# A change to a kernel

A Trainium2 kernel in Tile. Each change is traced through the code before it is run; then its result is given, and at the end why.

## The inputs

From the reference program:

~~~python
kernel_name = 'mk_adaln_ffn_d1_seqx_r2_2e9d1d'
~~~

The reference program's inputs, by name, type and shape:

~~~text
x: float32 [8, 512, 2048]
itok_B_0_23: int32 [8]
L0_cond_W: float32 [2048, 2048]
L0_cond_b: float32 [2048]
L0_cond_lora_As: float32 [32, 2048, 16]
L0_cond_lora_Bs: float32 [32, 16, 2048]
L0_ffn_route_w: float32 [8, 2048]
L0_ffn_A: float32 [8, 16, 2048]
L0_ffn_Bw: float32 [8, 2048, 16]
~~~

## The kernel

This version passes the check below.

~~~python
from contextlib import ExitStack
import concourse.bass as bass
import concourse.tile as tile
from concourse import mybir
from concourse.bass import ds, ts
from concourse.masks import make_identity
from concourse._compat import with_exitstack
F32 = mybir.dt.float32
I32 = mybir.dt.int32
ALU = mybir.AluOpType
AX = mybir.AxisListType
COND_SCALING = 2.0
@with_exitstack
def kernel_body(
    ctx: ExitStack,
    tc: tile.TileContext,
    x: bass.AP,
    itok: bass.AP,
    w: bass.AP,
    bias: bass.AP,
    cond_a: bass.AP,
    cond_b: bass.AP,
    proj: bass.AP,
    ffn_b: bass.AP,
    out: bass.AP,
):
    nc = tc.nc
    P = 128
    Q = 32
    NQ = P // Q
    B, T, D = x.shape
    DO = w.shape[0]
    NP = proj.shape[1]
    ER = ffn_b.shape[0]
    E = NP - ER
    R = ER // E
    NJ = D // P
    NO = DO // P
    DQ = D // NQ
    U = 256
    UPB = T // U
    NU = B * UPB
    TPU = U // P
    NG = U // Q
    GJ = 4
    PH = P // 2
    HB = B // 2
    assert B * R == P and ER == P
    const = ctx.enter_context(tc.tile_pool(name="const", bufs=1))
    cpool = ctx.enter_context(tc.tile_pool(name="cpool", bufs=6))
    rpool = ctx.enter_context(tc.tile_pool(name="rpool", bufs=4))
    xpool = ctx.enter_context(tc.tile_pool(name="xpool", bufs=5))
    dpool = ctx.enter_context(tc.tile_pool(name="dpool", bufs=2))
    small = ctx.enter_context(tc.tile_pool(name="small", bufs=2))
    ps_s = ctx.enter_context(tc.tile_pool(name="ps_s", bufs=2, space=bass.MemoryType.PSUM))
    def chunked(copy, dst, src):
        copy(
            dst.rearrange("p j (i a) -> p j i a", a=Q),
            src.rearrange("p (i j a) -> p j i a", i=NQ, a=Q),
        )
    ctx.enter_context(tc.manual_schedule())
    it_i = const.tile([P, B], I32, name="it_i")
    nc.gpsimd.dma_start(out=it_i, in_=itok.to_broadcast([P, B]))
    pj = cpool.tile([P, NO, NP], F32, tag="c", name="pj")
    proj_v = proj.rearrange("(c p) e -> p c e", p=P)
    bias_sb = const.tile([P, NO], F32, name="bias_sb")
    fb = const.tile([P, NJ, P], F32, name="fb")
    w_tiles = []
    def load_w(oc):
        wt = rpool.tile([P, D], F32, tag="r", name=f"w_{oc}")
        nc.sync.dma_start(out=wt, in_=w[ts(oc, P), :])
        w_tiles.append(wt)
    units = [UPB * (b + h * HB) + k for b in range(HB) for h in range(2) for k in range(UPB)]
    x_tiles = {}
    def rows_of(dram, u):
        b, k = divmod(u, UPB)
        return dram[b, ts(k, U), :].rearrange("(g t) (i d) -> i t g d", t=Q, i=NQ)
    def load_x(u):
        xt = xpool.tile([P, NG, DQ], F32, tag="x", name=f"x_{u}")
        src = rows_of(x, u)
        for i, eng in ((0, nc.sync), (2, nc.scalar), (1, nc.sync), (3, nc.scalar)):
            eng.dma_start(out=xt[ts(i, Q)], in_=src[i])
        x_tiles[u] = xt
    nc.scalar.dma_start(out=pj[:, :2], in_=proj_v[:, :2])
    load_w(0)
    nc.scalar.dma_start(out=pj[:, 2:], in_=proj_v[:, 2:])
    nc.scalar.dma_start(out=bias_sb, in_=bias)
    for oc in range(1, 4):
        load_w(oc)
    ident = const.tile([P, P], F32, name="ident")
    make_identity(nc, ident)
    own_i = const.tile([P, B], I32, name="own_i")
    nc.gpsimd.iota(own_i, pattern=[[-R, B]], base=0, channel_multiplier=1)
    own = const.tile([P, B], F32, name="own")
    nc.vector.tensor_copy(own, own_i)
    ge0 = const.tile([P, B], F32, name="ge0")
    nc.vector.tensor_scalar(ge0, own, 0.0, None, ALU.is_ge)
    mask = const.tile([P, B], F32, name="mask")
    nc.vector.tensor_scalar(mask, own, float(R - 1), None, ALU.is_le)
    nc.vector.tensor_tensor(mask, mask, ge0, ALU.mult)
    rank_i = const.tile([P, E], I32, name="rank_i")
    nc.gpsimd.iota(rank_i, pattern=[[-1, E]], base=E, channel_multiplier=0)
    rank = const.tile([P, E], F32, name="rank")
    nc.vector.tensor_copy(rank, rank_i)
    it_f = const.tile([P, B], F32, name="it_f")
    nc.vector.tensor_scalar(it_f, it_i, float(R), None, ALU.mult)
    nc.vector.tensor_tensor(it_f, it_f, own, ALU.add)
    nc.vector.tensor_tensor(it_f, it_f, mask, ALU.mult)
    row_f = const.tile([P, 1], F32, name="row_f")
    nc.vector.tensor_reduce(row_f, it_f, AX.X, ALU.add)
    row_i = const.tile([P, 1], I32, name="row_i")
    nc.vector.tensor_copy(row_i, row_f)
    raw = [xpool.tile([P, 2, D], F32, tag="x", name=f"raw_{k}") for k in range(2)]
    ad_b = raw[0][:, 0, :]
    nc.gpsimd.indirect_dma_start(
        out=ad_b,
        out_offset=None,
        in_=cond_b,
        in_offset=bass.IndirectOffsetOnAxis(ap=row_i, axis=0),
    )
    ad_ar = raw[0][:, 1, :]
    nc.gpsimd.indirect_dma_start(
        out=ad_ar,
        out_offset=None,
        in_=cond_a,
        in_offset=bass.IndirectOffsetOnAxis(ap=row_i, axis=0),
    )
    ad_a = const.tile([P, NJ, P], F32, name="ad_a")
    chunked(nc.gpsimd.tensor_copy, ad_a, ad_ar)
    c_sb = cpool.tile([P, NJ, NP], F32, tag="c", name="c_sb")
    GRP = 512 // NP
    groups = [(j0, min(GRP, NJ - j0)) for j0 in range(0, NJ, GRP)]
    c0b = const.tile([P, NP], F32, name="c0b")
    gm = const.tile([P, B, NP], F32, name="gm")
    with tc.tile_pool(name="ps_c", bufs=len(groups), space=bass.MemoryType.PSUM) as ps_c:
        pcs = [
            ps_c.tile([P, GRP, NP], F32, tag="pc", name=f"pc_{j0}") for j0, n in groups
        ]
        def fold_w(oc):
            wv = dpool.tile([P, NJ, P], F32, tag="d", name=f"wv_{oc}")
            chunked(nc.scalar.copy, wv, w_tiles[oc])
            for pc, (j0, n) in zip(pcs, groups):
                for k in range(n):
                    nc.tensor.matmul(
                        pc[:, k, :],
                        wv[:, j0 + k, :],
                        pj[:, oc, :],
                        start=(oc == 0 and k == 0),
                        stop=(oc == NO - 1),
                        skip_group_check=True,
                    )
                if oc == NO - 1:
                    nc.scalar.copy(c_sb[:, j0 : j0 + n, :], pc[:, :n, :])
        def fold_bias():
            pb = ps_s.tile([1, NP], F32, tag="s", name="pb")
            for oc in range(NO):
                nc.tensor.matmul(
                    pb,
                    bias_sb[:, oc : oc + 1],
                    pj[:, oc, :],
                    start=(oc == 0),
                    stop=(oc == NO - 1),
                )
            c0 = const.tile([1, NP], F32, name="c0")
            nc.vector.tensor_copy(c0, pb)
            nc.gpsimd.partition_broadcast(c0b, c0)
        ad_bT = raw[1][:, 1, :].rearrange("p (c q) -> p c q", q=P)
        def turn_adapters(g):
            pt = ps_s.tile([P, 4, P], F32, tag="s", name=f"pbT_{g}")
            for k in range(4):
                nc.tensor.transpose(pt[:, k, :], ad_b[:, ts(4 * g + k, P)], ident)
            nc.scalar.copy(ad_bT[:, 4 * g : 4 * g + 4, :], pt)
        def project_adapters():
            pg = ps_s.tile([P, NP], F32, tag="s", name="pg")
            for oc in range(NO):
                nc.tensor.matmul(
                    pg,
                    ad_bT[:, oc, :],
                    pj[:, oc, :],
                    start=(oc == 0),
                    stop=(oc == NO - 1),
                )
            g_sb = const.tile([P, NP], F32, name="g_sb")
            nc.vector.tensor_copy(g_sb, pg)
            for b in range(B):
                nc.vector.tensor_scalar(
                    gm[:, b, :], g_sb, mask[:, b : b + 1], COND_SCALING, ALU.mult, ALU.mult
                )
        for oc in range(NO):
            fold_w(oc)
            if oc + 4 < NO:
                load_w(oc + 4)
            if oc == 2:
                fbr = raw[1][:, 0, :]
                nc.scalar.dma_start(out=fbr, in_=ffn_b)
                chunked(nc.gpsimd.tensor_copy, fb, fbr)
            if oc in (3, 6, 9):
                load_x(units[oc // 3 - 1])
            if oc == 7:
                fold_bias()
            if oc in (8, 9, 10, 11):
                turn_adapters(oc - 8)
            if oc == 12:
                project_adapters()
                load_x(units[3])
    ps_m = ctx.enter_context(tc.tile_pool(name="ps_m", bufs=2, space=bass.MemoryType.PSUM))
    ps_d = ctx.enter_context(tc.tile_pool(name="ps_d", bufs=2, space=bass.MemoryType.PSUM))
    m_tiles = {}
    def fold_adapters(b):
        pair = (b, b + HB)
        for bb in pair:
            m_tiles[bb] = cpool.tile([P, NJ, NP], F32, tag="c", name=f"m_{bb}")
        for j0, n in groups:
            pms = [
                ps_m.tile([P, GRP, NP], F32, tag="m", name=f"pm_{bb}_{j0}") for bb in pair
            ]
            for k in range(n):
                for h, bb in enumerate(pair):
                    nc.tensor.matmul(
                        pms[h][:, k, :],
                        ad_a[ts(h, PH), j0 + k, :],
                        gm[ts(h, PH), bb, :],
                        start=True,
                        stop=True,
                    )
            for h, bb in enumerate(pair):
                nc.vector.tensor_tensor(
                    m_tiles[bb][:, j0 : j0 + n, :],
                    c_sb[:, j0 : j0 + n, :],
                    pms[h][:, :n, :],
                    ALU.add,
                )
    xT_tiles = {}
    wh_tiles = {}
    whT_tiles = {}
    def turn_x(u, t):
        xT = rpool.tile([P, NJ, P], F32, tag="r", name=f"xT_{u}_{t}")
        nc.vector.transpose(
            xT.rearrange("p j (g t) -> p g j t", t=Q),
            x_tiles[u][:, ts(t, NQ), :].rearrange("p g (j a) -> p g j a", a=Q),
        )
        xT_tiles[u, t] = xT
    def heads(u, t):
        xT = xT_tiles.pop((u, t))
        m = m_tiles[u // UPB]
        ph = ps_s.tile([P, NP], F32, tag="s", name=f"ph_{u}_{t}")
        for j in range(NJ):
            nc.tensor.matmul(
                ph, xT[:, j, :], m[:, j, :], start=(j == 0), stop=(j == NJ - 1)
            )
        n = f"{u}_{t}"
        hl = small.tile([P, NP], F32, tag="hl", name=f"hl_{n}")
        nc.vector.tensor_tensor(hl, ph, c0b, ALU.add)
        top = small.tile([P, 1], F32, tag="top", name=f"top_{n}")
        nc.vector.tensor_reduce(top, hl[:, ER:NP], AX.X, ALU.max)
        key = small.tile([P, E], F32, tag="key", name=f"key_{n}")
        nc.vector.tensor_scalar(key, hl[:, ER:NP], top, None, ALU.is_equal)
        nc.vector.tensor_tensor(key, key, rank, ALU.mult)
        win = small.tile([P, 1], F32, tag="win", name=f"win_{n}")
        nc.vector.tensor_reduce(win, key, AX.X, ALU.max)
        rw = small.tile([P, E], F32, tag="rw", name=f"rw_{n}")
        nc.vector.tensor_scalar(rw, rank, win, top, ALU.is_equal, ALU.mult)
        wh = small.tile([P, ER], F32, tag="wh", name=f"wh_{n}")
        nc.vector.tensor_tensor(
            wh.rearrange("p (e r) -> p e r", r=R),
            hl[:, :ER].rearrange("p (e r) -> p e r", r=R),
            rw.unsqueeze(2).to_broadcast([P, E, R]),
            ALU.mult,
        )
        wh_tiles[u, t] = wh
    def turn_heads(u):
        pw = ps_s.tile([P, TPU, P], F32, tag="s", name=f"pw_{u}")
        for t in range(TPU):
            nc.tensor.transpose(pw[:, t, :], wh_tiles.pop((u, t)), ident)
        whT = small.tile([P, U], F32, tag="whT", name=f"whT_{u}")
        nc.scalar.copy(whT.rearrange("p (t q) -> p t q", q=P), pw)
        whT_tiles[u] = whT
    def delta(u, j0):
        pd = ps_d.tile([P, GJ, U], F32, tag="d", name=f"pd_{u}_{j0}")
        for k in range(GJ):
            nc.tensor.matmul(pd[:, k, :], fb[:, j0 + k, :], whT_tiles[u], start=True, stop=True)
        dl = dpool.tile([P, NG, GJ * Q], F32, tag="d", name=f"dl_{u}_{j0}")
        nc.vector.transpose(
            dl.rearrange("p g (k a) -> p k g a", a=Q),
            pd.rearrange("p k (g t) -> p k g t", t=Q),
        )
        xs = x_tiles[u][:, :, ds(j0 * Q, GJ * Q)]
        nc.gpsimd.tensor_tensor(xs, xs, dl, ALU.add)
    def store(u):
        xt = x_tiles.pop(u)
        dst = rows_of(out, u)
        for i, eng in ((0, nc.sync), (2, nc.gpsimd), (1, nc.sync), (3, nc.gpsimd)):
            eng.dma_start(out=dst[i], in_=xt[ts(i, Q)])
    fold_adapters(0)
    for t in range(TPU):
        turn_x(units[0], t)
    for n in range(NU + 1):
        u = units[n] if n < NU else None
        v = units[n - 1] if n else None
        w_ = units[n + 1] if n + 1 < NU else None
        if u is not None:
            heads(u, 0)
        if v is not None:
            delta(v, 0)
            delta(v, GJ)
        if w_ is not None:
            turn_x(w_, 0)
        if u is not None:
            heads(u, 1)
        if v is not None:
            delta(v, 2 * GJ)
            delta(v, 3 * GJ)
            store(v)
            if n + 3 < NU:
                load_x(units[n + 3])
        if w_ is not None:
            turn_x(w_, 1)
        if u is not None:
            turn_heads(u)
            if n % (2 * UPB) == 2 * UPB - 2 and n // (2 * UPB) + 1 < HB:
                fold_adapters(n // (2 * UPB) + 1)
def kernel(
    x,
    itok_B_0_23,
    L0_cond_W,
    L0_cond_b,
    L0_cond_lora_As,
    L0_cond_lora_Bs,
    L0_ffn_route_w,
    L0_ffn_A,
    L0_ffn_Bw,
):
    import numpy as np
    import concourse.bacc as bacc
    from concourse.bass_utils import run_bass_kernel_spmd
    slots, d, r = L0_cond_lora_As.shape
    e, do, _ = L0_ffn_Bw.shape
    laid = {
        "x": np.asarray(x),
        "itok": np.asarray(itok_B_0_23).reshape(1, -1),
        "w": np.asarray(L0_cond_W),
        "bias": np.asarray(L0_cond_b).reshape(-1, 128).T,
        "cond_a": np.asarray(L0_cond_lora_As).transpose(0, 2, 1).reshape(slots * r, d),
        "cond_b": np.asarray(L0_cond_lora_Bs).reshape(slots * r, -1),
        "proj": np.concatenate(
            [np.asarray(L0_ffn_A).reshape(e * r, -1), np.asarray(L0_ffn_route_w)]
        ).T,
        "ffn_b": np.asarray(L0_ffn_Bw).transpose(0, 2, 1).reshape(e * r, do),
    }
    nc = bacc.Bacc("TRN2", target_bir_lowering=False, num_devices=1)
    arrays, args = {}, []
    for name, a in laid.items():
        a = np.ascontiguousarray(a)
        arrays[f"in_{name}_dram"] = a
        args.append(
            nc.dram_tensor(
                f"in_{name}_dram", a.shape, mybir.dt.from_np(a.dtype), kind="ExternalInput"
            ).ap()
        )
    args.append(nc.dram_tensor("out_0_dram", x.shape, F32, kind="ExternalOutput").ap())
    with tile.TileContext(nc) as tc:
        kernel_body(tc, *args)
    res = run_bass_kernel_spmd(nc, [arrays], core_ids=[0])
    return res.results[0]["out_0_dram"]
~~~

## The check

Each version is built for the chip and then run in the instruction-level simulator with its race detector on. The run must end, and the outputs must be finite and agree with the reference within bounds. A version can fail by a data race, a semaphore race, a deadlock, NaN or inf, wrong values, a read of memory that it has not written, or a refusal by the build. The simulator fills memory that was never written with NaN and refuses most reads of bytes that still belong to an earlier tile. Tile gives a tile its slot at its first write; tiles of one tag take their slots in the order in which the code first writes them, while other ready work may be reordered; a deadlock over slots is found when the kernel is built.

## Change 1, to the kernel above

~~~diff
--- before.py
+++ after.py
@@ -41,56 +41,63 @@
     UPB = T // U
     NU = B * UPB
     TPU = U // P
+    NT = NU * TPU
     NG = U // Q
+    HJ = NJ // 2
     GJ = 4
-    PH = P // 2
-    HB = B // 2
-    assert B * R == P and ER == P
+    NA = NP + R
+    assert B * R == P and ER == P and DO == D and B == 2 * NQ
     const = ctx.enter_context(tc.tile_pool(name="const", bufs=1))
-    cpool = ctx.enter_context(tc.tile_pool(name="cpool", bufs=6))
     rpool = ctx.enter_context(tc.tile_pool(name="rpool", bufs=4))
     xpool = ctx.enter_context(tc.tile_pool(name="xpool", bufs=5))
-    dpool = ctx.enter_context(tc.tile_pool(name="dpool", bufs=2))
+    dpool = ctx.enter_context(tc.tile_pool(name="dpool", bufs=3))
     small = ctx.enter_context(tc.tile_pool(name="small", bufs=2))
     ps_s = ctx.enter_context(tc.tile_pool(name="ps_s", bufs=2, space=bass.MemoryType.PSUM))
-    def chunked(copy, dst, src):
-        copy(
-            dst.rearrange("p j (i a) -> p j i a", a=Q),
-            src.rearrange("p (i j a) -> p j i a", i=NQ, a=Q),
-        )
     ctx.enter_context(tc.manual_schedule())
     it_i = const.tile([P, B], I32, name="it_i")
     nc.gpsimd.dma_start(out=it_i, in_=itok.to_broadcast([P, B]))
-    pj = cpool.tile([P, NO, NP], F32, tag="c", name="pj")
-    proj_v = proj.rearrange("(c p) e -> p c e", p=P)
-    bias_sb = const.tile([P, NO], F32, name="bias_sb")
-    fb = const.tile([P, NJ, P], F32, name="fb")
+    pj = const.tile([P, NO, NP], F32, name="pj")
+    proj_v = proj.rearrange("(i j a) e -> j i a e", i=NQ, a=Q)
+    w_v = w.rearrange("(i j a) d -> j i a d", i=NQ, a=Q)
+    def load_pj(j):
+        nc.sync.dma_start(out=pj[:, j, :], in_=proj_v[j])
     w_tiles = []
-    def load_w(oc):
-        wt = rpool.tile([P, D], F32, tag="r", name=f"w_{oc}")
-        nc.sync.dma_start(out=wt, in_=w[ts(oc, P), :])
+    def load_w(j):
+        wt = rpool.tile([P, D], F32, tag="r", name=f"w_{j}")
+        nc.sync.dma_start(out=wt, in_=w_v[j])
         w_tiles.append(wt)
-    units = [UPB * (b + h * HB) + k for b in range(HB) for h in range(2) for k in range(UPB)]
+    load_pj(0)
+    load_w(0)
+    load_pj(1)
+    load_w(1)
+    for j in (2, 3):
+        load_pj(j)
+    load_w(2)
+    for j in (4, 5):
+        load_pj(j)
+    load_w(3)
     x_tiles = {}
     def rows_of(dram, u):
         b, k = divmod(u, UPB)
-        return dram[b, ts(k, U), :].rearrange("(g t) (i d) -> i t g d", t=Q, i=NQ)
+        return dram[b, ts(k, U), :].rearrange("(g t) (i d) -> g i t d", t=Q, i=NQ)
     def load_x(u):
         xt = xpool.tile([P, NG, DQ], F32, tag="x", name=f"x_{u}")
         src = rows_of(x, u)
-        for i, eng in ((0, nc.sync), (2, nc.scalar), (1, nc.sync), (3, nc.scalar)):
-            eng.dma_start(out=xt[ts(i, Q)], in_=src[i])
+        for g in range(NG):
+            nc.sync.dma_start(out=xt[:, g, :], in_=src[g])
         x_tiles[u] = xt
-    nc.scalar.dma_start(out=pj[:, :2], in_=proj_v[:, :2])
-    load_w(0)
-    nc.scalar.dma_start(out=pj[:, 2:], in_=proj_v[:, 2:])
-    nc.scalar.dma_start(out=bias_sb, in_=bias)
-    for oc in range(1, 4):
-        load_w(oc)
     ident = const.tile([P, P], F32, name="ident")
     make_identity(nc, ident)
+    warm = const.tile([P, 1], F32, name="warm")
+    nc.scalar.copy(warm, ident[:, :1])
     own_i = const.tile([P, B], I32, name="own_i")
     nc.gpsimd.iota(own_i, pattern=[[-R, B]], base=0, channel_multiplier=1)
+    quad_i = const.tile([P, NQ, 2], I32, name="quad_i")
+    nc.gpsimd.iota(
+        quad_i, pattern=[[1 - 2 * R * NQ, NQ], [-R * NQ, 2]], base=0, channel_multiplier=NQ
+    )
+    rank_i = const.tile([P, E], I32, name="rank_i")
+    nc.gpsimd.iota(rank_i, pattern=[[-1, E]], base=E, channel_multiplier=0)
     own = const.tile([P, B], F32, name="own")
     nc.vector.tensor_copy(own, own_i)
     ge0 = const.tile([P, B], F32, name="ge0")
@@ -98,48 +105,84 @@
     mask = const.tile([P, B], F32, name="mask")
     nc.vector.tensor_scalar(mask, own, float(R - 1), None, ALU.is_le)
     nc.vector.tensor_tensor(mask, mask, ge0, ALU.mult)
-    rank_i = const.tile([P, E], I32, name="rank_i")
-    nc.gpsimd.iota(rank_i, pattern=[[-1, E]], base=E, channel_multiplier=0)
     rank = const.tile([P, E], F32, name="rank")
     nc.vector.tensor_copy(rank, rank_i)
-    it_f = const.tile([P, B], F32, name="it_f")
-    nc.vector.tensor_scalar(it_f, it_i, float(R), None, ALU.mult)
-    nc.vector.tensor_tensor(it_f, it_f, own, ALU.add)
-    nc.vector.tensor_tensor(it_f, it_f, mask, ALU.mult)
-    row_f = const.tile([P, 1], F32, name="row_f")
-    nc.vector.tensor_reduce(row_f, it_f, AX.X, ALU.add)
-    row_i = const.tile([P, 1], I32, name="row_i")
+    quad = const.tile([P, B], F32, name="quad")
+    nc.vector.tensor_copy(quad, quad_i.rearrange("p i h -> p (i h)"))
+    nc.vector.tensor_tensor(quad, quad, mask, ALU.mult)
+    base = const.tile([P, 1], F32, name="base")
+    nc.vector.tensor_reduce(base, quad, AX.X, ALU.add)
+    odd = const.tile([P, 1], F32, name="odd")
+    nc.vector.tensor_reduce(
+        odd, mask.rearrange("p (i h) -> p h i", h=2)[:, 1, :], AX.X, ALU.add
+    )
+    it_f = const.tile([P, NQ, 2], F32, name="it_f")
+    nc.vector.tensor_scalar(
+        it_f, it_i.rearrange("p (k h) -> p k h", h=2), float(R * NQ), None, ALU.mult
+    )
+    row_f = const.tile([P, NQ], F32, name="row_f")
+    nc.vector.tensor_tensor(row_f, it_f[:, :, 1], it_f[:, :, 0], ALU.subtract)
+    nc.vector.tensor_scalar(row_f, row_f, odd, base, ALU.mult, ALU.add)
+    nc.vector.tensor_tensor(row_f, row_f, it_f[:, :, 0], ALU.add)
+    row_i = const.tile([P, NQ], I32, name="row_i")
     nc.vector.tensor_copy(row_i, row_f)
     raw = [xpool.tile([P, 2, D], F32, tag="x", name=f"raw_{k}") for k in range(2)]
-    ad_b = raw[0][:, 0, :]
-    nc.gpsimd.indirect_dma_start(
-        out=ad_b,
-        out_offset=None,
-        in_=cond_b,
-        in_offset=bass.IndirectOffsetOnAxis(ap=row_i, axis=0),
-    )
-    ad_ar = raw[0][:, 1, :]
-    nc.gpsimd.indirect_dma_start(
-        out=ad_ar,
-        out_offset=None,
-        in_=cond_a,
-        in_offset=bass.IndirectOffsetOnAxis(ap=row_i, axis=0),
-    )
-    ad_a = const.tile([P, NJ, P], F32, name="ad_a")
-    chunked(nc.gpsimd.tensor_copy, ad_a, ad_ar)
-    c_sb = cpool.tile([P, NJ, NP], F32, tag="c", name="c_sb")
+    def gather(k, table):
+        v = raw[0][:, k, :].rearrange("p (k d) -> p k d", k=NQ)
+        for m in range(NQ):
+            nc.gpsimd.indirect_dma_start(
+                out=v[:, m, :],
+                out_offset=None,
+                in_=table.rearrange("s (i d) -> (s i) d", i=NQ),
+                in_offset=bass.IndirectOffsetOnAxis(ap=row_i[:, m : m + 1], axis=0),
+            )
+        return v
+    ad_br = gather(0, cond_b)
+    ad_ar = gather(1, cond_a)
+    bias_o = const.tile([P, NO], F32, name="bias_o")
+    nc.gpsimd.dma_start(out=bias_o, in_=bias)
+    fbr = raw[1][:, 0, :]
+    nc.gpsimd.dma_start(out=fbr, in_=ffn_b)
+    s16 = const.tile([P, R], F32, name="s16")
+    nc.vector.tensor_reduce(s16, ident.rearrange("p (b r) -> p r b", r=R), AX.X, ALU.add)
+    sel = const.tile([P, NQ, Q], F32, name="sel")
+    nc.vector.memset(sel, 0.0)
+    nc.vector.tensor_copy(sel[:, :, :R], s16.unsqueeze(1).to_broadcast([P, NQ, R]))
+    one = const.tile([P, NQ, Q], F32, name="one")
+    nc.vector.memset(one, 0.0)
+    nc.vector.memset(one[:, :, R : R + 1], 1.0)
+    hls = []
+    for k in range(2):
+        h = const.tile([P, Q], F32, name=f"hls_{k}")
+        nc.vector.memset(h, 0.0)
+        nc.vector.memset(h[:, R : R + 1], 1.0)
+        hls.append(h)
+    cm = const.tile([P, NJ, NA + R], F32, name="cm")
+    ad_aT = const.tile([P, NJ, P], F32, name="ad_aT")
+    ad_bT = raw[1][:, 1, :].rearrange("p (j q) -> p j q", q=P)
+    fb = const.tile([P, NJ, P], F32, name="fb")
+    g4 = const.tile([P, B, NP], F32, name="g4")
     GRP = 512 // NP
     groups = [(j0, min(GRP, NJ - j0)) for j0 in range(0, NJ, GRP)]
-    c0b = const.tile([P, NP], F32, name="c0b")
-    gm = const.tile([P, B, NP], F32, name="gm")
+    def turn(dst, src, h):
+        nc.vector.transpose(
+            dst[:, ts(h, HJ), :].rearrange("p j (g t) -> p g j t", t=Q),
+            src.rearrange("p g (j a) -> p g j a", a=Q)[:, :, ts(h, HJ), :],
+        )
+    def chunked(copy, dst, src, h):
+        copy(
+            dst[:, ts(h, HJ), :].rearrange("p j (i a) -> p j i a", a=Q),
+            src.rearrange("p (i j a) -> p j i a", i=NQ, a=Q)[:, ts(h, HJ)],
+        )
     with tc.tile_pool(name="ps_c", bufs=len(groups), space=bass.MemoryType.PSUM) as ps_c:
         pcs = [
             ps_c.tile([P, GRP, NP], F32, tag="pc", name=f"pc_{j0}") for j0, n in groups
         ]
         def fold_w(oc):
             wv = dpool.tile([P, NJ, P], F32, tag="d", name=f"wv_{oc}")
-            chunked(nc.scalar.copy, wv, w_tiles[oc])
-            for pc, (j0, n) in zip(pcs, groups):
+            chunked(nc.scalar.copy, wv, w_tiles[oc], 0)
+            chunked(nc.vector.tensor_copy, wv, w_tiles[oc], 1)
+            for q, (pc, (j0, n)) in enumerate(zip(pcs, groups)):
                 for k in range(n):
                     nc.tensor.matmul(
                         pc[:, k, :],
@@ -150,175 +193,216 @@
                         skip_group_check=True,
                     )
                 if oc == NO - 1:
-                    nc.scalar.copy(c_sb[:, j0 : j0 + n, :], pc[:, :n, :])
-        def fold_bias():
-            pb = ps_s.tile([1, NP], F32, tag="s", name="pb")
-            for oc in range(NO):
-                nc.tensor.matmul(
-                    pb,
-                    bias_sb[:, oc : oc + 1],
-                    pj[:, oc, :],
-                    start=(oc == 0),
-                    stop=(oc == NO - 1),
-                )
-            c0 = const.tile([1, NP], F32, name="c0")
-            nc.vector.tensor_copy(c0, pb)
-            nc.gpsimd.partition_broadcast(c0b, c0)
-        ad_bT = raw[1][:, 1, :].rearrange("p (c q) -> p c q", q=P)
-        def turn_adapters(g):
-            pt = ps_s.tile([P, 4, P], F32, tag="s", name=f"pbT_{g}")
-            for k in range(4):
-                nc.tensor.transpose(pt[:, k, :], ad_b[:, ts(4 * g + k, P)], ident)
-            nc.scalar.copy(ad_bT[:, 4 * g : 4 * g + 4, :], pt)
+                    copy = nc.scalar.copy if q % 2 == 0 else nc.vector.tensor_copy
+                    copy(cm[:, j0 : j0 + n, R:NA], pc[:, :n, :])
+        bias_q = const.tile([P, NJ], F32, name="bias_q")
+        bp = const.tile([P, NP], F32, name="bp")
+        def turn_bias():
+            for i in range(NQ):
+                for k in range(NQ):
+                    nc.gpsimd.tensor_copy(
+                        bias_q[ts(i, Q)].rearrange("p (h k) -> p k h", k=NQ)[:, k, :],
+                        bias_o[ts(k, Q), ts(i, NQ)],
+                    )
+        def fold_bias(js):
+            for j in js:
+                if j == 0:
+                    nc.vector.tensor_scalar(bp, pj[:, 0, :], bias_q[:, :1], None, ALU.mult)
+                else:
+                    nc.vector.scalar_tensor_tensor(
+                        bp, pj[:, j, :], bias_q[:, j : j + 1], bp, ALU.mult, ALU.add
+                    )
+        gm = const.tile([P, B, NP], F32, name="gm")
+        c0q = const.tile([P, NP], F32, name="c0q")
         def project_adapters():
             pg = ps_s.tile([P, NP], F32, tag="s", name="pg")
-            for oc in range(NO):
+            for j in range(NO):
                 nc.tensor.matmul(
-                    pg,
-                    ad_bT[:, oc, :],
-                    pj[:, oc, :],
-                    start=(oc == 0),
-                    stop=(oc == NO - 1),
+                    pg, ad_bT[:, j, :], pj[:, j, :], start=(j == 0), stop=(j == NO - 1)
                 )
-            g_sb = const.tile([P, NP], F32, name="g_sb")
-            nc.vector.tensor_copy(g_sb, pg)
             for b in range(B):
                 nc.vector.tensor_scalar(
-                    gm[:, b, :], g_sb, mask[:, b : b + 1], COND_SCALING, ALU.mult, ALU.mult
+                    gm[:, b, :], pg, mask[:, b : b + 1], COND_SCALING, ALU.mult, ALU.mult
                 )
+            pb = ps_s.tile([P, NP], F32, tag="s", name="pb")
+            nc.tensor.matmul(
+                pb, one.rearrange("p i s -> p (i s)"), bp, start=True, stop=True
+            )
+            nc.scalar.copy(c0q, pb)
+        def spread_adapters(b0):
+            n = min(GRP, B - b0)
+            pq = ps_s.tile([P, GRP, NP], F32, tag="s", name=f"pq_{b0}")
+            nc.tensor.matmul(
+                pq[:, :n, :],
+                sel.rearrange("p i s -> p (i s)"),
+                gm[:, b0 : b0 + n, :],
+                start=True,
+                stop=True,
+            )
+            nc.vector.tensor_tensor(
+                g4[:, b0 : b0 + n, :],
+                pq[:, :n, :],
+                c0q.unsqueeze(1).to_broadcast([P, n, NP]),
+                ALU.add,
+            )
         for oc in range(NO):
             fold_w(oc)
             if oc + 4 < NO:
+                if oc + 6 < NO:
+                    load_pj(oc + 6)
                 load_w(oc + 4)
             if oc == 2:
-                fbr = raw[1][:, 0, :]
-                nc.scalar.dma_start(out=fbr, in_=ffn_b)
-                chunked(nc.gpsimd.tensor_copy, fb, fbr)
-            if oc in (3, 6, 9):
-                load_x(units[oc // 3 - 1])
-            if oc == 7:
-                fold_bias()
-            if oc in (8, 9, 10, 11):
-                turn_adapters(oc - 8)
+                turn_bias()
+            if oc in (4, 5):
+                chunked(nc.gpsimd.tensor_copy, fb, fbr, oc - 4)
+            if oc in (5, 6):
+                turn(ad_bT, ad_br, oc - 5)
+            if oc in (7, 8):
+                turn(ad_aT, ad_ar, oc - 7)
+            if oc in (9, 10):
+                fold_bias(range(8 * (oc - 9), 8 * (oc - 8)))
+            if oc in (7, 9, 11):
+                load_x((oc - 7) // 2)
             if oc == 12:
                 project_adapters()
-                load_x(units[3])
-    ps_m = ctx.enter_context(tc.tile_pool(name="ps_m", bufs=2, space=bass.MemoryType.PSUM))
+            if oc in (13, 14):
+                spread_adapters(GRP * (oc - 13))
+            if oc == 13:
+                for b in range(2):
+                    nc.scalar.copy(
+                        cm[:, :, ds(b * NA, R)], ad_aT[:, :, ts(b, R)]
+                    )
+                turn_x0 = True
+    ps_h = ctx.enter_context(tc.tile_pool(name="ps_h", bufs=2, space=bass.MemoryType.PSUM))
     ps_d = ctx.enter_context(tc.tile_pool(name="ps_d", bufs=2, space=bass.MemoryType.PSUM))
-    m_tiles = {}
-    def fold_adapters(b):
-        pair = (b, b + HB)
-        for bb in pair:
-            m_tiles[bb] = cpool.tile([P, NJ, NP], F32, tag="c", name=f"m_{bb}")
-        for j0, n in groups:
-            pms = [
-                ps_m.tile([P, GRP, NP], F32, tag="m", name=f"pm_{bb}_{j0}") for bb in pair
-            ]
-            for k in range(n):
-                for h, bb in enumerate(pair):
-                    nc.tensor.matmul(
-                        pms[h][:, k, :],
-                        ad_a[ts(h, PH), j0 + k, :],
-                        gm[ts(h, PH), bb, :],
-                        start=True,
-                        stop=True,
-                    )
-            for h, bb in enumerate(pair):
-                nc.vector.tensor_tensor(
-                    m_tiles[bb][:, j0 : j0 + n, :],
-                    c_sb[:, j0 : j0 + n, :],
-                    pms[h][:, :n, :],
-                    ALU.add,
-                )
     xT_tiles = {}
+    ph_tiles = {}
+    hT_tiles = {}
     wh_tiles = {}
+    pw_tiles = {}
     whT_tiles = {}
-    def turn_x(u, t):
-        xT = rpool.tile([P, NJ, P], F32, tag="r", name=f"xT_{u}_{t}")
-        nc.vector.transpose(
-            xT.rearrange("p j (g t) -> p g j t", t=Q),
-            x_tiles[u][:, ts(t, NQ), :].rearrange("p g (j a) -> p g j a", a=Q),
-        )
-        xT_tiles[u, t] = xT
-    def heads(u, t):
-        xT = xT_tiles.pop((u, t))
-        m = m_tiles[u // UPB]
-        ph = ps_s.tile([P, NP], F32, tag="s", name=f"ph_{u}_{t}")
-        for j in range(NJ):
+    dl_tiles = {}
+    def batch_of(t):
+        return t // (TPU * UPB)
+    def turn_x(t, h):
+        if t >= NT:
+            return
+        if h == 0:
+            xT_tiles[t] = rpool.tile([P, NJ, P], F32, tag="r", name=f"xT_{t}")
+        u, k = divmod(t, TPU)
+        turn(xT_tiles[t], x_tiles[u][:, ts(k, NQ), :], h)
+    def heads(t, h):
+        s = batch_of(t) % 2
+        if h == 0:
+            ph_tiles[t] = ps_h.tile([P, NA], F32, tag="h", name=f"ph_{t}")
+        for j in range(h * HJ, (h + 1) * HJ):
             nc.tensor.matmul(
-                ph, xT[:, j, :], m[:, j, :], start=(j == 0), stop=(j == NJ - 1)
-            )
-        n = f"{u}_{t}"
-        hl = small.tile([P, NP], F32, tag="hl", name=f"hl_{n}")
-        nc.vector.tensor_tensor(hl, ph, c0b, ALU.add)
-        top = small.tile([P, 1], F32, tag="top", name=f"top_{n}")
-        nc.vector.tensor_reduce(top, hl[:, ER:NP], AX.X, ALU.max)
-        key = small.tile([P, E], F32, tag="key", name=f"key_{n}")
-        nc.vector.tensor_scalar(key, hl[:, ER:NP], top, None, ALU.is_equal)
-        nc.vector.tensor_tensor(key, key, rank, ALU.mult)
-        win = small.tile([P, 1], F32, tag="win", name=f"win_{n}")
+                ph_tiles[t],
+                xT_tiles[t][:, j, :],
+                cm[:, j, ds(s * R, NA)],
+                start=(j == 0),
+                stop=(j == NJ - 1),
+            )
+    def turn_low(t):
+        s = batch_of(t) % 2
+        nc.scalar.copy(hls[t % 2][:, :R], ph_tiles[t][:, ds(s * NP, R)])
+        hT = small.tile([P, Q], F32, tag="hT", name=f"hT_{t}")
+        nc.vector.transpose(hT, hls[t % 2])
+        hT_tiles[t] = hT
+    def add_low(t):
+        b = batch_of(t)
+        s = b % 2
+        hT = hT_tiles.pop(t)
+        for i in range(NQ):
+            nc.tensor.matmul(
+                ph_tiles[t][ts(i, Q), ds((1 - s) * R, NP)],
+                hT[ts(i, Q), :],
+                g4[ts(i, Q), b, :],
+                start=False,
+                stop=True,
+                skip_group_check=True,
+                tile_position=(i * Q, i * Q),
+            )
+    def route(t):
+        s = batch_of(t) % 2
+        ph = ph_tiles.pop(t)[:, ds((1 - s) * R, NP)]
+        top = small.tile([P, 1], F32, tag="top", name=f"top_{t}")
+        nc.vector.tensor_reduce(top, ph[:, ER:NP], AX.X, ALU.max)
+        key = small.tile([P, E], F32, tag="key", name=f"key_{t}")
+        nc.vector.scalar_tensor_tensor(key, ph[:, ER:NP], top, rank, ALU.is_equal, ALU.mult)
+        win = small.tile([P, 1], F32, tag="win", name=f"win_{t}")
         nc.vector.tensor_reduce(win, key, AX.X, ALU.max)
-        rw = small.tile([P, E], F32, tag="rw", name=f"rw_{n}")
+        rw = small.tile([P, E], F32, tag="rw", name=f"rw_{t}")
         nc.vector.tensor_scalar(rw, rank, win, top, ALU.is_equal, ALU.mult)
-        wh = small.tile([P, ER], F32, tag="wh", name=f"wh_{n}")
+        wh = small.tile([P, ER], F32, tag="wh", name=f"wh_{t}")
         nc.vector.tensor_tensor(
             wh.rearrange("p (e r) -> p e r", r=R),
-            hl[:, :ER].rearrange("p (e r) -> p e r", r=R),
+            ph[:, :ER].rearrange("p (e r) -> p e r", r=R),
             rw.unsqueeze(2).to_broadcast([P, E, R]),
             ALU.mult,
         )
-        wh_tiles[u, t] = wh
-    def turn_heads(u):
-        pw = ps_s.tile([P, TPU, P], F32, tag="s", name=f"pw_{u}")
-        for t in range(TPU):
-            nc.tensor.transpose(pw[:, t, :], wh_tiles.pop((u, t)), ident)
-        whT = small.tile([P, U], F32, tag="whT", name=f"whT_{u}")
-        nc.scalar.copy(whT.rearrange("p (t q) -> p t q", q=P), pw)
-        whT_tiles[u] = whT
-    def delta(u, j0):
-        pd = ps_d.tile([P, GJ, U], F32, tag="d", name=f"pd_{u}_{j0}")
+        wh_tiles[t] = wh
+    def turn_heads(t):
+        u, k = divmod(t, TPU)
+        pw = ps_s.tile([P, P], F32, tag="s", name=f"pw_{t}")
+        nc.tensor.transpose(pw, wh_tiles.pop(t), ident)
+        if k == 0:
+            whT_tiles[u] = small.tile([P, U], F32, tag="whT", name=f"whT_{u}")
+        nc.scalar.copy(whT_tiles[u][:, ts(k, P)], pw)
+    def delta(u, q):
+        pd = ps_d.tile([P, GJ, U], F32, tag="d", name=f"pd_{u}_{q}")
         for k in range(GJ):
-            nc.tensor.matmul(pd[:, k, :], fb[:, j0 + k, :], whT_tiles[u], start=True, stop=True)
-        dl = dpool.tile([P, NG, GJ * Q], F32, tag="d", name=f"dl_{u}_{j0}")
+            nc.tensor.matmul(
+                pd[:, k, :], fb[:, GJ * q + k, :], whT_tiles[u], start=True, stop=True
+            )
+        dl_tiles[u, q] = pd
+    def add_delta(u, q):
+        pd = dl_tiles.pop((u, q))
+        dl = dpool.tile([P, NG, GJ * Q], F32, tag="d", name=f"dl_{u}_{q}")
         nc.vector.transpose(
             dl.rearrange("p g (k a) -> p k g a", a=Q),
             pd.rearrange("p k (g t) -> p k g t", t=Q),
         )
-        xs = x_tiles[u][:, :, ds(j0 * Q, GJ * Q)]
+        xs = x_tiles[u][:, :, ts(q, GJ * Q)]
         nc.gpsimd.tensor_tensor(xs, xs, dl, ALU.add)
-    def store(u):
-        xt = x_tiles.pop(u)
-        dst = rows_of(out, u)
-        for i, eng in ((0, nc.sync), (2, nc.gpsimd), (1, nc.sync), (3, nc.gpsimd)):
-            eng.dma_start(out=dst[i], in_=xt[ts(i, Q)])
-    fold_adapters(0)
-    for t in range(TPU):
-        turn_x(units[0], t)
-    for n in range(NU + 1):
-        u = units[n] if n < NU else None
-        v = units[n - 1] if n else None
-        w_ = units[n + 1] if n + 1 < NU else None
-        if u is not None:
-            heads(u, 0)
-        if v is not None:
-            delta(v, 0)
-            delta(v, GJ)
-        if w_ is not None:
-            turn_x(w_, 0)
-        if u is not None:
-            heads(u, 1)
-        if v is not None:
-            delta(v, 2 * GJ)
-            delta(v, 3 * GJ)
-            store(v)
-            if n + 3 < NU:
-                load_x(units[n + 3])
-        if w_ is not None:
-            turn_x(w_, 1)
-        if u is not None:
-            turn_heads(u)
-            if n % (2 * UPB) == 2 * UPB - 2 and n // (2 * UPB) + 1 < HB:
-                fold_adapters(n // (2 * UPB) + 1)
+        if q == NQ - 1:
+            xt = x_tiles.pop(u)
+            dst = rows_of(out, u)
+            for g in range(NG):
+                nc.sync.dma_start(out=dst[g], in_=xt[:, g, :])
+            if u + 5 < NU:
+                load_x(u + 5)
+    def piece(n):
+        n -= 2 * TPU + 1
+        return divmod(n, NQ) if 0 <= n < NQ * NU else None
+    load_x(3)
+    load_x(4)
+    for h in range(2):
+        turn_x(0, h)
+    for n in range(2 * NT + 2 * TPU + 1):
+        t, h = divmod(n, 2)
+        if t < NT:
+            heads(t, h)
+        if h == 0 and 0 < t <= NT:
+            route(t - 1)
+        if piece(n - 1):
+            add_delta(*piece(n - 1))
+        turn_x(t + 1, h)
+        if piece(n):
+            delta(*piece(n))
+        if h == 0 and 0 < t <= NT:
+            turn_heads(t - 1)
+        if h == 1 and t < NT:
+            turn_low(t)
+            add_low(t)
+            b, k = divmod(t, TPU * UPB)
+            if k == 0 and 0 < b < B - 1:
+                nc.scalar.copy(
+                    cm[:, :, ds((b + 1) % 2 * NA, R)], ad_aT[:, :, ts(b + 1, R)]
+                )
+                if b == 2:
+                    pass
+    add_delta(*piece(2 * NT + 2 * TPU))
 def kernel(
     x,
     itok_B_0_23,
~~~

### Trace

1. Hunks in order.
 - Setup: `cpool` removed, `dpool` goes to 3 buffers, new `NT`, `HJ`, `NA`, and the assert fixes `B == 2 * NQ`.
 - Loads: `pj` moves to `const`. `pj`, `w` and `x` now go through permuted DRAM views, all on sync, and units run in natural order.
 - Index code: `quad_i`, `base`, `odd`, and a four-column `row_i`. Eight gathers fill `raw[0]`.
 - Constants: `sel`, `one`, `hls`, `cm`, `ad_aT`, `g4`.
 - Fold loop: `fold_w` split over two engines, `turn_bias`, `fold_bias`, `project_adapters`, `spread_adapters`.
 - Main loop: `ps_h` replaces `ps_m`. `heads`, `turn_low`, `add_low`, `route`, `turn_heads`, `delta` and `add_delta` run on half-steps.

2. Sizes. NQ=4, so B=8; B*R=128 gives R=16, and ER=128 gives E=8. NP=136, NA=152, GRP=512//136=3. The bias calls cover 8*2 chunks, which fits NJ=16, so D=DO=2048, NO=16, DQ=512 and `groups` has 6 entries.

3. const holds pj 8.5, cm 10.5, ad_aT 8, fb 8, g4 4.25, gm 4.25 and about 3.5 of small tiles. With `small` the sum is near 190 KiB, well under about 208. PSUM: 2+6=8 banks in the fold, then ps_s 2, ps_h 2 and ps_d 2*2, again 8. It fits.

4. Do the permuted contractions agree? `w_v[j]` and `proj_v[j]` both put row i*512+j*32+a on partition 32i+a, so the sum over DO is unchanged. `chunked` puts column i*512+j*32+a at wv[:, j, 32i+a]. `turn` puts the same feature of x on partition 32i+a of xT[:, j]. They match. The source of these DMAs is [4,32,n] against a [128,n] destination. Element counts and order agree; the builder's shape check is not printed.

5. Gather indices. Partition p=32i+16h+r must fetch row (itok[2m+h]*16+r)*4+i. Under the mask `quad_i` is 4p-127i-64h = 4r+i. `odd` is h. `row_f` is 64*(it1-it0)*h + 4r+i + 64*it0, the wanted row. `turn(ad_bT, ad_br, ...)` then gives column m*32+t, that is slot 2m+h, rank r. Correct.

6. xpool slots: raw_0, raw_1, x_0, x_1, x_2, then x_3 and x_4 after the fold loop. raw_0 is last read by `turn(ad_aT, ...)` at oc 8, raw_1 by `project_adapters` at oc 12. Both reads precede the loads, so no cycle arises. `load_x(u + 5)` follows the store of u, and x_5 is loaded at n=9 while `turn_x` needs it at n=18.

7. Bias: j=4h+k maps to `bias_o[32k+a, 4i+h]`, as `turn_bias` writes. `pb` carries the sum only in rows 32i+16, and c0q is zero in the other rows.

8. `cm` columns: 0:16 hold the even adapter, 16:152 the shared part, 152:168 the odd adapter. With s=0 the low part is ph[0:16] and the heads are ph[16:152]. With s=1 the heads are ph[0:136] and low is ph[136:152]. The refill at batch b writes slot (b+1)%2, which batch b's window leaves out. It runs for b=1..6, so adapters 2..7 arrive. This closes.

9. `add_low` uses start=False after `heads` finished. The bits of those columns were set by `heads`, so the PE adds. Rows 0:16 of `hT` are the low part and row 16 is one; rows 17:31 are zero in `hls` and also in g4, where it is written.

10. Do the four `add_low` matmuls collide? They use four row tiles and write four different quadrants of one bank. The Trainium skill's PSUM page quotes a vendor rule against different row tiles in one bank at once, while the measured collision between row tiles is given for the same bank and quadrant. Here column tile i goes with row tile i, so no quadrant is shared. This stays a possible race on every tile, not a certain one.

11. Who writes `g4[:, b, :]` for each b? The writer is `spread_adapters(b0)`, covering b0 to b0+n-1 with n=min(3, 8-b0). The calls are `if oc in (13, 14): spread_adapters(GRP * (oc - 13))`.
 - oc=13: b0=0, writes b=0,1,2.
 - oc=14: b0=3, writes b=3,4,5.
 - oc=15: no call. b0=6, which would write 6 and 7, never occurs.

12. Does another line write those rows? `g4 = const.tile([P, B, NP], ...)` has no memset; `sel`, `one` and `hls` have theirs. No call follows the loop. Could GRP be 4? That needs NP at most 128, but ER alone is 128 and E is positive. B is fixed at 8 by the assert. So g4[:, 6:8, :] is never written.

13. The reader: `add_low(t)` has b=t//(TPU*UPB) and takes `g4[ts(i, Q), b, :]` as moving operand. The main loop runs t to NT-1, so b reaches 6 and 7. At the first tile of batch 6 the PE reads 136 unwritten columns in every quadrant. They hold NaN, which would spread into ph, `route`, whT and the output of the last two batches.

14. Remaining places. `piece(n)` gives (0,0) at n=5, after `turn_heads(1)` at n=4. The last delta is at n=2NT+4 and its add follows the loop. Each `route` instruction reads one PSUM tensor with SBUF partners, which is legal. `turn_x0 = True` and `pass` do nothing.

15. Weighing. The unwritten g4 rows are certain on every schedule and are met at the first tile of batch 6. The row-tile question in step 10 and the DMA view shapes in step 4 come earlier but are only possible. The forecast is a read of never-written memory, whose nearest alternative report is NaN in the output.

Verdict before the run: it reads memory that it has not written, or goes out of bounds (chance of passing: 3 in 100).

### Result

The version read memory that it had not written, or went out of bounds.

~~~text
RuntimeError: Attempt to read data for sbuf tensor g4_175 (id: 38) accessed memory that's uninitialized
~~~

## Trying a fix

Steps 11 to 13 found this fault. The message's g4_175 is the const tile g4, whose rows g4[:, 6:8, :] stay unwritten because spread_adapters runs only for oc 13 and 14; add_low reads them from batch 6 on. The missing call is b0=6, which oc 15 can supply.

~~~diff
--- before.py
+++ after.py
@@ -266,5 +266,5 @@
             if oc == 12:
                 project_adapters()
-            if oc in (13, 14):
+            if oc in (13, 14, 15):
                 spread_adapters(GRP * (oc - 13))
             if oc == 13:
~~~

With GRP=3 the three calls start at 0, 3 and 6 and write 3, 3 and 2 batches, so all eight have a writer before the main loop. gm and c0q are ready from oc 12, and the extra pq tile takes a ps_s slot in rotation, with no new space. What remains is the row-tile question in add_low and wrong values that the early stop hid; the index, bias and cm arithmetic agree, so a pass is likely. Chance of passing: 83 in 100.

The patched version passed the check.

The run confirms that the third call fills the last two batches of `g4` and that nothing hidden behind the stop fails the check; it was not run on a chip. The patch cures the fault by computing the missing values. It gives up no part of the change. `pcs` are grouped by `GRP` too, but through `groups`, which reaches every chunk, so no other place needs mending.

## Why change 1 failed

The deciding rule is the check's own: a matmul whose moving operand lies in SBUF that was never written fails. Before the change the tiles filled in parts were filled in full: four calls of `turn_adapters`, at four chunks each, covered the 16 chunks of `ad_bT`, `gm` was written in `for b in range(B)`, `c0b` in one broadcast, and `fold_adapters` wrote each pair's `m_tiles` over all of `groups`.

A chip would be harmed too (not run): the PE would multiply whatever bytes SBUF held into the heads of the last two batches, in place of their adapter product and bias.

The trace in hindsight. Steps 11 to 13 decided the verdict and hold: three batches per call, two calls, no memset, and a reader that goes on to batch 6.

Step 14 overstates one thing: not each `route` instruction reads PSUM, since the reduce into `win` and the `tensor_scalar` into `rw` read only SBUF. None reads more than one PSUM tensor, so its conclusion that they are legal stands.

Step 4 left the builder's shape check for the split DMA views open; the patched version has the same views, so the build accepts them. Step 3 used rounded sizes, with a wide margin. Step 10's row-tile doubt also applies to the patched version: the simulator accepts it, but for a chip the question stays unsettled.

To carry over. When a tile is filled in groups by calls tied to particular loop trips, multiply the number of calls by the group size, compare with the tile's extent, and then find the highest index its reader takes.
